# A change to a kernel

A Trainium2 kernel in raw Bass. Each change is traced through the code before it is run; then its result is given, and at the end why.

## The inputs

From the reference program:

~~~python
kernel_name = 'mk_vit_tower_cls_d2_tok_img256_r4_68784e'
~~~

The reference program's inputs, by name, type and shape:

~~~text
x: float32 [128, 1, 96, 96]
cls_tok: float32 [1, 1, 64]
L0_tok_W: float32 [7, 64]
L0_tok_b: float32 [64]
L0_attn_base_phases: float32 [2048, 64]
L0_attn_Wk1: float32 [64, 64]
L0_attn_bk1: float32 [64]
L0_attn_Wk2: float32 [64, 32]
L0_attn_bk2: float32 [32]
L0_attn_Wq1: float32 [64, 64]
L0_attn_bq1: float32 [64]
L0_attn_Wq2: float32 [64, 32]
L0_attn_bq2: float32 [32]
L0_attn_Wvc: float32 [64, 64]
L0_attn_bvc: float32 [64]
L0_attn_Wvp: float32 [64, 64]
L0_attn_bvp: float32 [64]
L0_attn_Wg1: float32 [64, 16]
L0_attn_bg1: float32 [16]
L0_attn_Wg2: float32 [16, 2]
L0_attn_bg2: float32 [2]
L0_attn_ln_g: float32 [64]
L0_attn_ln_b: float32 [64]
L0_attn_Wo: float32 [64, 64]
L0_attn_bo: float32 [64]
L0_ffn_Wg: float32 [8, 64]
L0_ffn_bg: float32 [8]
L0_ffn_W1: float32 [8, 256, 64]
L0_ffn_b1: float32 [8, 256]
L0_ffn_W2: float32 [8, 64, 256]
L0_ffn_b2: float32 [8, 64]
L1_attn_nu_log: float32 [64]
L1_attn_theta_log: float32 [64]
L1_attn_gamma_log: float32 [64]
L1_attn_B_re: float32 [64, 64]
L1_attn_B_im: float32 [64, 64]
L1_attn_C_re: float32 [64, 64]
L1_attn_C_im: float32 [64, 64]
L1_ffn_ln1_w: float32 [64]
L1_ffn_ln2_w: float32 [64]
L1_ffn_wq: float32 [64, 64]
L1_ffn_wk: float32 [32, 64]
L1_ffn_wv: float32 [32, 64]
L1_ffn_wo: float32 [64, 64]
L1_ffn_router_w: float32 [8, 64]
L1_ffn_w1: float32 [8, 170, 64]
L1_ffn_w2: float32 [8, 64, 170]
L1_ffn_w3: float32 [8, 170, 64]
~~~

## The kernel

This version passes the check below. Parts that the changes do not touch are left out, as marked.

~~~python
import numpy as np
import concourse.bass as bass
from concourse import mybir
from contextlib import ExitStack
F32 = mybir.dt.float32
F32R = mybir.dt.float32r
ALU = mybir.AluOpType
ACT = mybir.ActivationFunctionType
AX = mybir.AxisListType
B = 128
D = 64
L = 65
T = 5
NT = L // T
TOK = T * B
HALF = TOK // 2
E = 8
BG = 8
NBG = B // BG
IMG = 96
GRID = 8
# ... lines 22 to 25 left out
def need(eng, sem, value):
    if not isinstance(value, int) or value > 0:
        eng.wait_ge(sem, value)
def take_waits(eng, taken):
    eng.sem_inc(taken, 1)
class Room:
# ... lines 32 to 34 left out
    def sb(self, name, shape, dt=F32):
        return self.ctx.enter_context(self.nc.sbuf_tensor(f"{self.phase}_{name}", shape, dt))
    def ps(self, name, rows, cols):
        banks = -(-cols // 512)
        return self.ctx.enter_context(self.nc.psum_tensor(f"{self.phase}_{name}", [rows, banks * 512], F32))
    def sems(self, names):
        new = [self.nc.alloc_semaphore(f"{self.phase}_{n}") for n in names.split()]
        self.mine += new
        return new
# ... lines 44 to 48 left out
        self.eng, self.sem, self.total, self.k, self.i, self.per = eng, sem, 0, 0, 0, 0
# ... lines 50 to 53 left out
        self.total, self.i, self.k, self.per = self.total + steps * self.per, 0, 0, 0
    def leave_straight(self):
        assert not self.per
        self.total, self.k = self.total + self.k, 0
# ... lines 58 to 69 left out
    chain.link(dve.tensor_reduce(mean, src, axis=AX.X, op=ALU.add))
# ... lines 71 to 73 left out
    chain.link(dve.tensor_reduce(var, sq, axis=AX.X, op=ALU.add))
# ... lines 75 to 89 left out
NH, HD = 4, 16
# ... lines 91 to 97 left out
def columns(widths):
    out, at = {}, 0
# ... lines 100 to 103 left out
def tokenizer(nc, x, dram_early, dram_middle, dram_late, early, middle, late, h, minus_half, nT):
    NR = 32
    CI = 8
    NBUF = 4
    ROUNDS = B // (NBUF * 2 * CI)
    ec, _ = columns(EARLY)
    with ExitStack() as ctx:
        def sb(name, shape, dt=F32):
            return ctx.enter_context(nc.sbuf_tensor(name, shape, dt))
        def sem(name):
            return ctx.enter_context(nc.semaphore(name))
# ... lines 115 to 117 left out
        psY = [ctx.enter_context(nc.psum_tensor(f"ps_rows{k}", [IMG, CI, NR], F32)) for k in range(2)]
# ... lines 119 to 124 left out
        cols_mm, cols_out, tok_mm, tok_out, cls_out, half_set, blank, ones = (
            sem(n) for n in ("cols_mm", "cols_out", "tok_mm", "tok_out", "cls_out", "half_set", "blank", "ones"))
        with nc.Block() as block:
            @block.sync
            def _(sp):
                sp.dma_start(early[:, ec["rowsT"]], dram_early[:, ec["rowsT"]]).then_inc(rows_in, 16)
                def load(n, k):
                    for rows in rows_mm:
                        need(sp, rows, (n - 1) * NBUF + k + 1)
                    at = (n * NBUF + k) * 2 * CI
# ... lines 135 to 210 left out
        sb = Room(nc, ctx, "attention0").sb
# ... lines 212 to 219 left out
def project0(nc, early, c, h, n_all, minus_half, nT, phi, gate_diff):
    with ExitStack() as ctx:
        room = Room(nc, ctx, "project0")
        sb, ps = room.sb, room.ps
# ... lines 224 to 235 left out
        act_taken, = room.sems("act_taken")
# ... lines 237 to 265 left out
                def step(g, ahead):
                    relu(g)
                    if ahead:
                        norm(g + 2)
                    phase(g)
# ... lines 271 to 292 left out
                def step(g, more):
                    act.wait_ge(p_A, g + 1)
                    need(act, p_B, g)
                    act.activation(tanh1[:, :], psA[:, 0:TOK], ACT.Tanh).then_inc(p_tanh1, 1)
                    if more:
                        keep_norm(g + 1)
                    act.wait_ge(p_B, g + 1)
                    need(act, p_abs, g)
                    act.activation(tanh2[:, :], psB[:, 0:TOK], ACT.Tanh, bias=early[:, c["bkq2"]]).then_inc(p_tanh2, 1)
# ... lines 302 to 348 left out
                def step(g, more):
                    gates_first_layer(g)
                    if more:
                        transposes(g + 1)
                    second_layer(g)
                    gates_second_layer(g, more)
                    if more:
                        first_layer(g + 1)
# ... lines 357 to 372 left out
def content0(nc, early, c, nT, phi, gate_diff, gates, cs, cs_diag):
    HB = BG // 2
    with ExitStack() as ctx:
        room = Room(nc, ctx, "content0")
        sb, ps = room.sb, room.ps
        kf, qf = sb("key_feat", [128, BG, L]), sb("query_feat", [128, BG, L])
        nTb = sb("nT_batches", [128, BG, L])
        val, score = sb("values", [128, BG, D]), sb("scores", [128, BG, L])
        ang, turns = sb("ang", [128, L]), sb("turns", [128, L])
        cs_norm, th = sb("cs_norm", [128, L]), sb("gate_tanh", [B, L])
        psV, psS, psO = ps("psV", L, BG * D), ps("psS", L, 1024), ps("psO", D, 1024)
        psV = psV[:, :].rearrange("s (b d) -> s b d", d=D)
        psS = psS[:, :].rearrange("s (k n) -> s k n", k=2)
        psO = psO[:, :].rearrange("d (k n) -> d k n", k=2)
        (c_blank, c_step, c_feat, c_nTb, c_V, c_val, c_S, c_score, c_O, c_out, c_ang, c_cs, c_tanh, c_tab) = room.sems(
            "blank step feat nTb V val S score O out ang cs tanh tab")
        def batches(t, i, rows=slice(0, 64)):
            return t[rows, :].rearrange("p (t b) -> p t b", b=B)[:, :, bass.ds(i * BG, BG)]
        with nc.Block() as block:
# ... lines 392 to 398 left out
            def _(act):
# ... lines 400 to 407 left out
                def values(i):
                    act.wait_ge(c_V, i + 1)
                    need(act, c_O, i)
                    act.copy(val[0:L, :, :], psV[:, :, :]).then_inc(c_val, 1)
# ... lines 412 to 420 left out
            def _(pe):
                def values(i):
                    pe.wait_ge(c_nTb, i + 1)
                    need(pe, c_val, i)
                    for b in range(BG):
                        last = pe.matmul(psV[:, b, :], nTb[:, b, :], early[:, c["wvc"]], start=True, stop=True)
                    last.then_inc(c_V, 1)
                def scores(i):
                    pe.wait_ge(c_feat, i * 2 + 2)
                    need(pe, c_score, i * 2)
                    for b in range(BG):
                        last = pe.matmul(psS[:, b // HB, (b % HB) * L:(b % HB + 1) * L], kf[:, b, :], qf[:, b, :],
                                         start=True, stop=True)
                    last.then_inc(c_S, 1)
# ... lines 435 to 451 left out
            def _(dve):
# ... lines 453 to 461 left out
                dve.tensor_tensor(cs_diag[:, :, :], early[:, c["stack2"]].unsqueeze(1).to_broadcast([128, L, D]),
                                  cs_norm[:, :].unsqueeze(2).to_broadcast([128, L, D]), ALU.mult).then_inc(c_tab, 1)
                def take_norm(i):
                    need(dve, c_V, i)
                    dve.tensor_copy(nTb[:, :, :].rearrange("p b t -> p t b"), batches(nT, i, slice(0, 128))).then_inc(c_nTb, 1)
# ... lines 467 to 474 left out
                def keep_outputs(i):
                    dve.wait_ge(c_O, i + 1)
                    for k in range(2):
                        out = phi[0:64, :].rearrange("p (t b) -> p b t", b=B)[:, bass.ds(i * BG + k * HB, HB), :]
                        last = dve.tensor_copy(out, psO[:, k, 0:HB * L].rearrange("s (b t) -> s b t", t=L))
                    last.then_inc(c_out, 1)
# ... lines 481 to 490 left out
def combine0(nc, early, c, h, n_all, minus_half, nT, content, gates, cs, cs_diag):
    with ExitStack() as ctx:
        room = Room(nc, ctx, "combine0")
        sb, ps = room.sb, room.ps
# ... lines 495 to 500 left out
        psP, psN = ps("psP", 128, TOK), ps("psN", 64, TOK)
        psQ, psC, psW = (ps(name, B, T * D)[:, 0:T * D].rearrange("b (t d) -> b t d", d=D)
                         for name in ("psQ", "psC", "psW"))
        (m_step, m_ones, m_P, m_z, m_Q, m_ct, m_C, m_pos, m_con, m_rstd_asked, m_rstd, m_normed, m_N, m_NT,
         m_W, m_sum, m_h, m_taken) = room.sems(
             "step ones P z Q ct C pos con rstd_asked rstd normed N NT W sum h taken")
        act_taken, = room.sems("act_taken")
        with nc.Block() as block:
# ... lines 509 to 514 left out
            def _(dve):
                chain = Chain(dve, m_step)
                def sums(g):
                    dve.wait_ge(m_P, g + 1)
                    need(dve, m_Q, g)
                    for t in range(T):
                        ins = dve.scalar_tensor_tensor(z[:, t, :], psP[:, t * B:(t + 1) * B],
# ... lines 522 to 525 left out
                        else:
                            ins.then_inc(m_z, 1)
# ... lines 528 to 543 left out
                def residual(g):
# ... lines 545 to 547 left out
                    dve.tensor_tensor(mix2[:, :, :], psW[:, :, :], n_all[:, tile, :], ALU.add).then_inc(m_sum, 1)
                    dve.wait_ge(m_sum, g + 1)
                    dve.tensor_tensor(h[:, tile, :], h[:, tile, :], mix2[:, :, :], ALU.add).then_inc(m_h, 1)
# ... lines 551 to 570 left out
            def _(act):
                def content_tile(g):
                    need(act, m_C, g)
                    take_waits(act, act_taken)
                    act.copy(ct[:, :], content[:, bass.ds(g * TOK, TOK)]).then_inc(m_ct, 1)
                def transposed_norm(g):
                    act.wait_ge(m_N, g + 1)
                    need(act, m_W, g)
                    act.activation(normedT[0:D, :], psN[:, 0:TOK], ACT.Identity, bias=early[0:D, c["lnb"]],
                                   scale=early[0:D, c["lng"]]).then_inc(m_NT, 1)
# ... lines 581 to 589 left out
            def _(pe):
# ... lines 591 to 597 left out
                def streams(g):
# ... lines 599 to 601 left out
                    take_waits(pe, m_taken)
# ... lines 603 to 610 left out
                def projection(g):
                    pe.wait_ge(m_normed, g + 1)
                    need(pe, m_NT, g)
                    take_waits(pe, m_taken)
# ... lines 615 to 636 left out
    for at, (values, place, top) in enumerate(((val, first, m1), (left, second, m2))):
        over = lambda x: x.unsqueeze(2).to_broadcast([B, T, E])
        yield from chain.spread(dve.tensor_reduce(top, values, axis=AX.X, op=ALU.max))
        yield from chain.spread(dve.tensor_tensor(eq, values, over(top), ALU.is_equal))
        yield from chain.spread(dve.tensor_tensor(ranked, eq, descend, ALU.mult))
        yield from chain.spread(dve.tensor_reduce(best, ranked, axis=AX.X, op=ALU.max))
# ... lines 643 to 646 left out
def over_bodies(eng, body, chain=None, per=0):
# ... lines 648 to 665 left out
def moe(nc, layer, late, early, src, resid, out, minus_half):
# ... lines 667 to 676 left out
    col_of, piece_ends, at = {}, [], 0
# ... lines 678 to 697 left out
        for half in range(2):
# ... lines 699 to 705 left out
    with ExitStack() as ctx:
        room = Room(nc, ctx, f"moe{layer}")
        sb, ps = room.sb, room.ps
# ... lines 709 to 723 left out
        MBANKS = 2 - layer
        psM = ps("psM", 128, MBANKS * 512)
        LOGITS_AT = TOK if layer == 0 else 128
        logits_ps = psM[:, LOGITS_AT:LOGITS_AT + 2 * T * E].rearrange("b (t x e) -> b t e x", x=2, e=E)
        (step, w_hi_set, w_lo_set, rstd_asked, rstd, n_set, hi_set, lo_set, T_mm, nTr_set, L_mm,
         L_read, exp_asked, exp_set, routed, up_mm, gate_mm, hid_act, hid_dve, down_mm, y_out, out_mm, scaled_set,
         summed, added, stored, pool_step, act_taken) = room.sems(
# ... lines 731 to 735 left out
        def wait_evicted(eng, g, u):
# ... lines 737 to 740 left out
        def wait_ring(eng, g, u):
# ... lines 742 to 760 left out
        with nc.Block() as block:
            @block.gpsimd
            def _(pool):
# ... lines 764 to 766 left out
                def add_up(g):
                    for t in range(T):
                        pool.wait_ge(scaled_set, g * T + (t + 1))
                        chain.link(pool.tensor_tensor(sum4[:, t, :], scaled[:, t, 0:4 * D], scaled[:, t, 4 * D:8 * D], ALU.add))
                        pool.sem_inc(summed, 1)
# ... lines 772 to 774 left out
                    pool.tensor_tensor(tile, tile, sum1[:, :, :], ALU.add).then_inc(added, 1)
# ... lines 776 to 788 left out
            def _(sp):
                if layer == 1:
                    with sp.Fori(0, NT) as g:
                        sp.wait_ge(added, g + 1)
                        sp.dma_start(out[:, bass.ds(g * T, T), :], resid[:, bass.ds(g * T, T), :]).then_inc(stored, 16)
                    sp.wait_ge(stored, 16 * NT)
            @block.scalar
            def _(act):
# ... lines 797 to 803 left out
                def high_parts(g):
                    act.wait_ge(n_set, g + 1)
                    need(act, T_mm, g * len(TURNS))
                    act.copy(split[:, :, 0:D].bitcast(F32R), nrm[:, :, :]).then_inc(hi_set, 1)
                def keep_transposed(g, slot, part):
                    t0, t1 = TURNS[part]
                    act.wait_ge(T_mm, g * len(TURNS) + (part + 1))
                    take_waits(act, act_taken)
                    act.copy(nTr[slot][:, t0 * B:t1 * B], psM[:, 0:(t1 - t0) * B]).then_inc(nTr_set, 1)
                def exponentials(g):
                    act.wait_ge(exp_asked, g + 1)
                    if layer == 0:
                        act.activation(tiny["ex"][:, :], tiny["diff"][:, :], ACT.Exp).then_inc(exp_set, 1)
                    else:
                        act.activation(small["prob"][:, :, :], small["d"][:, :, :], ACT.Tanh, scale=0.5).then_inc(exp_set, 1)
                def read_y(g, slot, p):
# ... lines 820 to 823 left out
                    if layer == 0:
                        ins = act.activation(dst, psY, ACT.Identity, bias=late[:, c["b2"]][:, p:p + 1])
                    else:
                        ins = act.copy(dst, psY)
                    ins.then_inc(y_out, 1)
# ... lines 829 to 866 left out
            def _(dve):
                chain = Chain(dve, step)
                def norm(g):
# ... lines 870 to 878 left out
                    dve.tensor_scalar(var, var, 1.0 / D, EPS_LN if layer == 0 else EPS_RMS, ALU.mult, ALU.add).then_inc(rstd_asked, 1)
# ... lines 880 to 886 left out
                    dve.tensor_tensor(split[:, :, D:], nrm[:, :, :], split[:, :, 0:D], ALU.subtract).then_inc(lo_set, 1)
# ... lines 888 to 893 left out
                def ask_routing(g):
                    dve.wait_ge(L_mm, g + 1)
                    dve.tensor_reduce(S["val"], logits_ps, axis=AX.X, op=ALU.add).then_inc(L_read, 1)
                    yield
                    dve.wait_ge(L_read, g + 1)
                    if layer == 0:
                        yield from chain.spread(dve.tensor_tensor(S["val"], S["val"],
                                                                  late[:, c["gbias0"]].unsqueeze(1).to_broadcast([B, T, E]), ALU.add))
                        yield from top_two(dve, chain, S["val"], (S["eq"], S["ranked"], S["left"], V["best"], S["first"],
                                           S["second"], V["m1"], V["m2"]), descend, 3e38)
                        dve.tensor_tensor(V["diff"], V["m2"], V["m1"], ALU.subtract).then_inc(exp_asked, 1)
# ... lines 905 to 909 left out
                def end_routing(g):
                    dst = weights[:, bass.ds(g * T, T), :]
                    if layer == 0:
                        dve.wait_ge(exp_set, g + 1)
# ... lines 914 to 918 left out
                        dve.tensor_tensor(dst, S["first"], S["second"], ALU.add).then_inc(routed, 1)
                    else:
# ... lines 921 to 930 left out
                        dve.wait_ge(exp_set, g + 1)
                        yield from chain.spread(dve.tensor_scalar(S["val"], S["prob"], -1.0, 1.0, ALU.mult, ALU.add))
                        yield from chain.spread(dve.reciprocal(S["eq"], S["val"]))
                        yield from chain.spread(dve.scalar_tensor_tensor(S["val"], S["prob"], 1.0, S["eq"], ALU.add, ALU.mult))
# ... lines 935 to 951 left out
                def evict(g, u):
# ... lines 953 to 958 left out
                    elif on_dve[u]:
# ... lines 960 to 962 left out
                        dve.tensor_scalar(hid[hid_of[u]][:, :], psU[u % 4][:, 0:HALF], late[:, c["b1"]][:, k:k + 1],
                                          0.0, ALU.add, ALU.max).then_inc(hid_dve, 1)
# ... lines 965 to 985 left out
                for n, end in enumerate(piece_ends + [NUP + E]):
# ... lines 987 to 992 left out
                    if layer == 0:
                        dve.tensor_tensor(dst, late[:, src_cols], high.bitcast(F32), ALU.subtract).then_inc(w_lo_set, 1)
                    else:
                        dve.scalar_tensor_tensor(dst, late[:, src_cols], late[:, c["ln2"]], high.bitcast(F32),
                                                 ALU.mult, ALU.subtract).then_inc(w_lo_set, 1)
# ... lines 998 to 1008 left out
            def _(pe):
# ... lines 1010 to 1020 left out
                def logits(g, slot):
                    pe.wait_ge(nTr_set, (g + 1) * len(TURNS))
                    need(pe, scaled_set, (g - 1) * T)
                    for t in range(T):
                        at = LOGITS_AT + t * 2 * E
                        last = pe.matmul(psM[:, at:at + 2 * E], nTr[slot][:, t * B:(t + 1) * B], w_gate[:, :], start=True, stop=True)
                    last.then_inc(L_mm, 1)
                def up(g, slot, u, first_tile=False):
                    p, half, chunk = units[u]
                    moving = nTr[slot][:, half * HALF:(half + 1) * HALF]
                    if u == 0 or layer == 1 and half == 1 and units[u - 1][1] == 0:
                        pe.wait_ge(nTr_set, g * len(TURNS) + (half + 1 if layer == 1 else 1))
# ... lines 1033 to 1060 left out
                def token_major(g, slot, t):
# ... lines 1062 to 1064 left out
                    for p in range(PAIRS):
                        at = 512 * (t % MBANKS) + p * 128
# ... lines 1067 to 1099 left out
def recurrence(nc, late, early, h, minus_half):
    c, ec = columns(LATE)[0], columns(EARLY)[0]
    with ExitStack() as ctx:
        room = Room(nc, ctx, "recur")
        sb, ps = room.sb, room.ps
# ... lines 1105 to 1108 left out
        n_tile, nT = sb("n_tile", [B, T, D]), sb("nT", [128, L * B])
# ... lines 1110 to 1112 left out
        psS = [ps(f"psS{k}", 128, B) for k in range(2)]
        (step, exps, ang_set, trig_set, tables, rstd_asked, rstd, n_set, T_mm, nT_set, S_mm, s_set, Y_mm, added, taken, blank) = \
            room.sems("step exps ang_set trig_set tables rstd_asked rstd n_set T_mm nT_set S_mm s_set Y_mm added taken blank")
        ident = early[:, ec["ident"]]
        with nc.Block() as block:
            @block.gpsimd
            def _(pool):
                pool.memset(in_w[64:, :], 0.0).then_inc(blank, 1)
                for g in range(NT):
                    pool.memset(nT[64:, g * TOK:(g + 1) * TOK], 0.0).then_inc(blank, 1)
# ... lines 1123 to 1126 left out
            def _(act):
                act.activation(modulus[:, :], late[:, c["nu"]], ACT.Exp).then_inc(exps, 1)
                act.wait_ge(exps, 1)
                act.activation(modulus[:, :], modulus[:, :], ACT.Exp, scale=-1.0).then_inc(exps, 1)
                act.activation(theta[:, :], late[:, c["theta"]], ACT.Exp).then_inc(exps, 1)
                act.activation(in_w[0:64, :], late[0:64, c["gamma"]], ACT.Exp).then_inc(exps, 1)
                act.wait_ge(ang_set, 1)
                act.activation(trig[:, :], ang[:, :], ACT.Sin).then_inc(trig_set, 1)
                with act.Fori(0, NT) as g:
                    for t in range(T):
                        act.wait_ge(S_mm, g * T + (t + 1))
                        act.copy(s[:, t, :], psS[t % 2][:, 0:B]).then_inc(s_set, 1)
            @block.tensor
            def _(pe):
                def transposes(g):
                    pe.wait_ge(n_set, g + 1)
                    need(pe, nT_set, g)
                    take_waits(pe, taken)
# ... lines 1145 to 1149 left out
                def states(g, more):
# ... lines 1151 to 1153 left out
                    take_waits(pe, taken)
                    enter(g, 0)
                    for t in range(T):
                        need(pe, s_set, g * T + t)
                        pe.matmul(psS[t % 2][:, 0:B], lam[:, :], s[:, (t - 1) % T, :], start=False, stop=True).then_inc(S_mm, 1)
# ... lines 1159 to 1176 left out
            def _(dve):
# ... lines 1178 to 1185 left out
                def keep_transposed(g):
                    dve.wait_ge(T_mm, g + 1)
                    dve.tensor_copy(tiles(nT, g)[0:D, :], psT[:, 0:TOK]).then_inc(nT_set, 1)
                def residual(g):
                    dve.wait_ge(Y_mm, g + 1)
                    tile = h[:, bass.ds(g * T, T), :].rearrange("b t d -> b (t d)")
                    dve.tensor_tensor(tile, tile, psY[:, 0:T * D], ALU.add).then_inc(added, 1)
# ... lines 1193 to 1202 left out
                chain.link(dve.tensor_tensor(trig[:, :], trig[:, :], modulus[:, 0:1].to_broadcast([128, 2]), ALU.mult))
                chain.link(dve.tensor_scalar(lam_part[:, :], late[:, c["rotJ"]], trig[:, 0:1], None, ALU.mult))
                dve.scalar_tensor_tensor(lam[:, :], ident, trig[:, 1:2], lam_part[:, :], ALU.mult, ALU.add).then_inc(tables, 1)
# ... lines 1206 to 1212 left out
                with dve.Fori(0, NT - 2) as g:
# ... lines 1214 to 1220 left out
def attention1(nc, late, early, h, x, minus_half):
    with ExitStack() as ctx:
        sb = Room(nc, ctx, "attention1").sb
        nT, qx, kx = sb("nT", [128, L * B]), sb("queries", [128, L * B]), sb("keys", [128, L * B])
        project1(nc, late, early, h, x, minus_half, nT, qx, kx)
        heads1(nc, late, early, nT, qx, kx)
        output1(nc, late, h, x, nT)
def project1(nc, late, early, h, x, minus_half, nT, qx, kx):
    c, ec = columns(LATE)[0], columns(EARLY)[0]
    with ExitStack() as ctx:
        room = Room(nc, ctx, "project1")
        sb, ps = room.sb, room.ps
# ... lines 1233 to 1235 left out
        (step, rstd_asked, rstd, x_set, rms_asked, rms, n_set, T_mm, nT_set, Q_mm, q_set, K_mm, k_parts_set, F_mm, k_set, taken, blank) = \
            room.sems("step rstd_asked rstd x_set rms_asked rms n_set T_mm nT_set Q_mm q_set K_mm k_parts_set F_mm k_set taken blank")
        act_taken, = room.sems("act_taken")
        with nc.Block() as block:
            @block.gpsimd
            def _(pool):
                for g in range(NT):
                    need(pool, rms, g)
                    pool.memset(nT[D:, g * TOK:(g + 1) * TOK], 0.0).then_inc(blank, 1)
# ... lines 1245 to 1248 left out
            def _(dve):
                chain = Chain(dve, step)
                def norm(g, during_rstd=None, during_rms=None):
                    tile = bass.ds(g * T, T)
# ... lines 1253 to 1259 left out
                    chain.link(dve.tensor_reduce(stats2[:, 1, :], sq[:, :, :], axis=AX.X, op=ALU.add))
                    dve.tensor_scalar(stats2[:, 1, :], stats2[:, 1, :], 1.0 / D, EPS_RMS, ALU.mult, ALU.add).then_inc(rms_asked, 1)
# ... lines 1262 to 1266 left out
                def rotate(g, mm, src, table, dst, done):
# ... lines 1268 to 1270 left out
                    angles = late[:, c[table]][:, bass.ds(g * T, T)].unsqueeze(2).to_broadcast([128, T, B])
                    dve.tensor_tensor(dst.rearrange("p (t b) -> p t b", b=B),
                                      src[:, 0:TOK].rearrange("p (t b) -> p t b", b=B), angles, ALU.mult).then_inc(done, 1)
                def keys(g):
                    rotate(g, K_mm, psK, "ropek", k_parts[:, :], k_parts_set)
                def queries(g):
                    rotate(g, Q_mm, psQ, "ropeq", tiles(qx, g), q_set)
# ... lines 1278 to 1281 left out
                with dve.Fori(0, NT - 2) as g:
                    chain.enter(g, NORM_LINKS + 2)
                    norm(g + 2, lambda: keys(g), lambda: queries(g))
                chain.leave(NT - 2)
                for g in range(NT - 2, NT):
                    keys(g)
                    queries(g)
            @block.scalar
            def _(act):
                def transposed(g):
                    act.wait_ge(T_mm, g + 1)
                    take_waits(act, act_taken)
                    act.activation(tiles(nT, g)[0:D, :], psT[:, 0:TOK], ACT.Copy, scale=late[0:D, c["ln1"]]).then_inc(nT_set, 1)
                def folded(g):
                    act.wait_ge(F_mm, g + 1)
                    take_waits(act, act_taken)
                    act.copy(tiles(kx, g), psF[:, 0:TOK]).then_inc(k_set, 1)
                transposed(0)
                with act.Fori(0, NT - 1) as g:
                    transposed(g + 1)
                    folded(g)
                folded(NT - 1)
            @block.tensor
            def _(pe):
                def transposes(g):
                    pe.wait_ge(n_set, g + 1)
                    need(pe, nT_set, g)
                    take_waits(pe, taken)
                    for t in range(T):
                        last = pe.transpose(psT[:, t * B:(t + 1) * B], n_tile[:, t, :], early[:, ec["ident"]])
                    last.then_inc(T_mm, 1)
                def product(g, psum, w, read, done):
                    pe.wait_ge(nT_set, g + 1)
                    pe.wait_ge(blank, g + 1)
                    need(pe, read, g)
                    take_waits(pe, taken)
                    for at, n in pieces():
                        last = pe.matmul(psum[:, at:at + n], late[:, c[w]], nT[:, bass.ds(g * TOK + at, n)],
                                         start=True, stop=True)
                    last.then_inc(done, 1)
                def fold(g):
                    pe.wait_ge(k_parts_set, g + 1)
                    need(pe, k_set, g)
                    for at, n in pieces():
                        last = pe.matmul(psF[:, at:at + n], late[:, c["fold"]], k_parts[:, at:at + n], start=True, stop=True)
                    last.then_inc(F_mm, 1)
                def step(g, more):
                    product(g, psK, "wkx", k_parts_set, K_mm)
                    if more:
                        transposes(g + 1)
                    product(g, psQ, "wqx", q_set, Q_mm)
                    fold(g)
                transposes(0)
                with pe.Fori(0, NT - 1) as g:
                    step(g, True)
                step(NT - 1, False)
def heads1(nc, late, early, nT, qx, kx):
    c, ec = columns(LATE)[0], columns(EARLY)[0]
    BF16 = mybir.dt.bfloat16
    HL = NH * L
    TQ = L - 1
    QUAD = 4
    NQ = B // QUAD
    PER = BG // QUAD
# ... lines 1346 to 1527 stand in the diff
    c, _ = columns(LATE)
    with ExitStack() as ctx:
        room = Room(nc, ctx, "output1")
        y_tile = [room.sb(f"y_tile{k}", [128, TOK]) for k in range(2)]
        psW = [room.ps(f"psW{k}", B, T * D) for k in range(2)]
        staged, W_mm, x_set, h_set = room.sems("staged W_mm x_set h_set")
        act_taken, = room.sems("act_taken")
        def over_tiles(eng, step):
            step(0, 0)
            step(1, 1)
            with eng.Fori(1, NT // 2) as n:
                step(n * 2, 0)
                step(n * 2 + 1, 1)
            step(NT - 1, 0)
        with nc.Block() as block:
            @block.scalar
            def _(act):
                def stage(g, k):
                    need(act, W_mm, g - 1)
                    take_waits(act, act_taken)
                    act.copy(y_tile[k][:, :], tiles(yT, g)).then_inc(staged, 1)
                over_tiles(act, stage)
            @block.tensor
            def _(pe):
                def project(g, k):
                    pe.wait_ge(staged, g + 1)
                    need(pe, x_set, g - 1)
                    for t in range(T):
                        last = pe.matmul(psW[k][:, t * D:(t + 1) * D], y_tile[k][:, t * B:(t + 1) * B], late[:, c["wo1"]],
                                         start=True, stop=True)
                    last.then_inc(W_mm, 1)
                over_tiles(pe, project)
            @block.vector
            def _(dve):
                def residual(g, k):
                    dve.wait_ge(W_mm, g + 1)
                    xt, ht = (a[:, bass.ds(g * T, T), :].rearrange("b t d -> b (t d)") for a in (x, h))
                    dve.tensor_tensor(xt, xt, psW[k][:, 0:T * D], ALU.add).then_inc(x_set, 1)
                    dve.wait_ge(x_set, g + 1)
                    dve.tensor_tensor(ht, ht, xt, ALU.add).then_inc(h_set, 1)
                over_tiles(dve, residual)
def program(nc, x, early_d, middle_d, late_d, out, phases=99):
    with ExitStack() as ctx:
        def sb(name, shape, dt=F32):
            return ctx.enter_context(nc.sbuf_tensor(name, shape, dt))
        early = sb("early", [128, columns(EARLY)[1]])
        late = sb("late", [128, columns(LATE)[1]])
# ... lines 1575 to 1577 left out
        with nc.sbuf_tensor("middle", [128, columns(MIDDLE)[1]], F32) as middle:
            with nc.sbuf_tensor("attention0_nT", [128, L * B], F32) as nT:
                tokenizer(nc, x, early_d, middle_d, late_d, early, middle, late, h, minus_half, nT)
                if phases > 1:
                    attention0(nc, early, h, n_all, minus_half, nT)
# ... lines 1583 to 1590 left out
def resize_matrix(n):
    scale = n / GRID
    at = (np.arange(GRID) + 0.5) * scale - 0.5
    w = np.maximum(0.0, 1.0 - np.abs(at[:, None] - np.arange(n)[None, :]) / scale)
    return w / w.sum(axis=1, keepdims=True)
# ... lines 1596 to 1602 left out
def shape_constants():
# ... lines 1604 to 1606 left out
    rows = np.concatenate([m2 @ lo2 @ lo1, m2 @ hi2 @ lo1, m1 @ lo1, m1 @ hi1])
    t = np.arange(L)
    is_cos = (np.arange(128) % 64 < 32)[:, None]
    top = (np.arange(128) < 64)[:, None]
    row = np.arange(128)
    s, q = np.meshgrid(t, t, indexing="ij")
    inv = 1.0 / 10000.0 ** (np.arange(0, HD, 2, dtype=np.float32) / HD)
    emb = np.outer(t.astype(np.float32), inv.astype(np.float32))
    emb = np.concatenate([emb, emb], axis=1).T
    swap_sign = np.where(np.arange(HD) < HD // 2, -1.0, 1.0)[:, None]
    rope = np.tile(np.concatenate([np.cos(emb), np.sin(emb) * swap_sign]), (NH, 1))
    J = np.zeros((128, 128))
    J[row[64:], row[:64]], J[row[:64], row[64:]] = -1, 1
    return {
        "rowsT": rows.T, "ident": np.eye(128), "stack2": np.concatenate([np.eye(64)] * 2),
        "quarter": np.where(top, 0.25, 0.0), "half_pi": np.where(top, PI / 2, 0.0),
# ... lines 1623 to 1627 left out
        "c_sign": np.where(top, 1.0, -1.0), "rotJ": J,
        "fold": (row[:, None] // 32 == row[None] // 32) & (row[:, None] % HD == row[None] % HD),
# ... lines 1630 to 1632 left out
def packed(widths, parts):
    cols, total = columns(widths)
    out = np.zeros((128, total), np.float32)
    for name, at in cols.items():
        a = np.asarray(parts[name], np.float32)
        out[:a.shape[0], at] = a.reshape(a.shape[0], -1)
    return out
def laid_out(i):
# ... lines 1641 to 1680 left out
    swap = (np.arange(HD) + HD // 2) % HD
    for name, w, per in (("wqx", f["wq"], 1), ("wkx", f["wk"], 2)):
        cols = []
        for hd in range(NH):
            own = w[(hd // per) * HD:(hd // per + 1) * HD]
            cols += [own, own[swap]]
        p[name] = np.concatenate(cols).T
    p["wv"] = f["wv"].T
    p["wvh"], p["wo1"] = np.zeros((D, NH, 32), np.float32), np.zeros((NH, 32, D), np.float32)
    for hd in range(NH):
        p["wvh"][:, hd, 0:HD] = f["wv"][hd // 2 * HD:(hd // 2 + 1) * HD].T
# ... lines 1692 to 1717 left out
~~~

## The check

Each version is built for the chip and then run in the instruction-level simulator with its race detector on. The run must end, and the outputs must be finite and agree with the reference within bounds. A version can fail by a data race, a semaphore race, a deadlock, NaN or inf, wrong values, a read of memory that it has not written, or a refusal by the build. The simulator fills memory that was never written with NaN and refuses most reads of bytes that still belong to an earlier tile.

## Change 1, to the kernel above

~~~diff
--- before.py
+++ after.py
@@ -1346,182 +1346,155 @@
     with ExitStack() as ctx:
         room = Room(nc, ctx, "heads1")
         sb, ps = room.sb, room.ps
-        qb = [sb(f"queries_b{k}", [128, BG, TQ]) for k in range(2)]
         kb = [sb(f"keys_b{k}", [128, BG, NH, L]) for k in range(2)]
-        nTb = sb("nT_b", [128, BG, L])
         val = [sb(f"values{k}", [128, BG, 2, 32]) for k in range(2)]
-        ones = sb("ones", [128, 32])
-        prob = [sb(f"prob{k}", [128, 2, NH, L]) for k in range(2)]
+        prob = [sb(f"prob{k}", [128, 2 * NH, L]) for k in range(3)]
         probT = [sb(f"probT{k}", [128, 2, NH, 128]) for k in range(2)]
-        top = [sb(f"top{k}", [128, 2, NH]) for k in range(2)]
-        inv = [sb(f"inv{k}", [128, QUAD * TQ]) for k in range(2)]
+        top, total, inv = ([sb(f"{name}{k}", [128, 2 * NH]) for k in range(2)] for name in ("top", "total", "inv"))
         mask, unit = sb("mask", [128, NH, L], BF16), sb("unit", [128, TQ], BF16)
         psS = [ps(f"psS{k}", 128, 1024)[:, :].rearrange("t (b n) -> t b n", b=2)[:, :, 0:HL] for k in range(2)]
         psP = ps("psP", L, 1024)[:, :].rearrange("s (b n) -> s b n", b=2)
         psO, psV = ps("psO", 128, 512), ps("psV", L, 512)[:, 0:BG * 32]
-        (consts, zeroed, kb_set, qb_set, nTb_set, V_mm, val_set, S_mm, top_set, sub_set, exp_set, P_mm, pT_set, O_mm,
-         inv_set, y_set, first_mm, first_set, act_taken) = room.sems(
-            "consts zeroed kb_set qb_set nTb_set V_mm val_set S_mm top_set sub_set exp_set P_mm pT_set O_mm "
-            "inv_set y_set first_mm first_set act_taken")
-        def batches(t, i, rows, times):
-            return t[rows, :].rearrange("p (t b) -> p t b", b=B)[:, times, bass.ds(i * BG, BG)]
-        def over_steps(eng, step):
-            for q in range(4):
-                step(q, q // PER, q, True, q >= 1, q >= 2)
-            with eng.Fori(1, NQ // 4 - 1) as n:
-                for k in range(4):
-                    step(n * 4 + k, n * 2 + k // PER, k, True, True, True)
-            for q in range(NQ - 4, NQ):
-                step(q, q // PER, q % 4, True, True, True)
-            step(NQ, NBG, 0, False, True, True)
-            step(NQ + 1, NBG, 1, False, False, True)
+        (consts, zeroed, kb_set, V_mm, val_set, S_mm, top_set, sub_set, exp_set, total_set, inv_set, prob_set, P_mm, pT_set,
+         O_mm, y_set, first_mm, first_set) = room.sems(
+            "consts zeroed kb_set V_mm val_set S_mm top_set sub_set exp_set total_set inv_set prob_set P_mm pT_set "
+            "O_mm y_set first_mm first_set")
+        def by_token(t):
+            return t[:, :].rearrange("p (t b) -> p t b", b=B)
+        def over_keys(per_row):
+            return per_row.unsqueeze(2).to_broadcast([128, per_row.shape[1], L])
         with nc.Block() as block:
             @block.gpsimd
             def _(pool):
-                def keys(i, k):
+                def keys(i):
                     need(pool, S_mm, (i - 1) * PER)
                     for hd in range(NH):
                         rows = slice(32 * hd, 32 * hd + 32)
-                        ins = pool.tensor_copy(kb[k][rows, :, hd, :].rearrange("p b t -> p t b"),
-                                               batches(kx, i, rows, slice(0, L)))
+                        ins = pool.tensor_copy(kb[i % 2][rows, :, hd, :].rearrange("p b t -> p t b"),
+                                               by_token(kx)[rows, :, i * BG:(i + 1) * BG])
                     ins.then_inc(kb_set, 1)
                     pool.wait_ge(kb_set, i + 1)
-                for k in range(2):
-                    pool.memset(kb[k][:, :, :, :], 0.0).then_inc(zeroed, 1)
-                    pool.wait_ge(zeroed, k + 1)
-                    keys(k, k)
-                with pool.Fori(1, NBG // 2) as n:
-                    keys(n * 2, 0)
-                    keys(n * 2 + 1, 1)
+                for i in range(NBG):
+                    if i < 2:
+                        pool.memset(kb[i][:, :, :, :], 0.0).then_inc(zeroed, 1)
+                        pool.wait_ge(zeroed, i + 1)
+                    keys(i)
             @block.tensor
             def _(pe):
-                def scores(q, i, k):
-                    group = k // PER
-                    if k % PER == 0:
-                        pe.wait_ge(qb_set, i + 1)
-                        pe.wait_ge(kb_set, i + 1)
+                def scores(q):
+                    i = q // PER
+                    pe.wait_ge(kb_set, i + 1)
                     need(pe, sub_set, q - 1)
                     for pair in range(2):
                         for j in range(2):
-                            pe.matmul(psS[k % 2][64 * j:64 * j + 64, pair, :], unit[:, :],
+                            pe.matmul(psS[q % 2][64 * j:64 * j + 64, pair, :], unit[:, :],
                                       mask[:, :, :].rearrange("t h s -> t (h s)"), start=True, stop=False)
                         for j in range(2):
-                            b = QUAD * (k % PER) + 2 * pair + j
-                            last = pe.matmul(psS[k % 2][64 * j:64 * j + 64, pair, :], qb[group][:, b, :],
-                                             kb[group][:, b, :, :].rearrange("p h s -> p (h s)"), start=False, stop=True)
+                            b = QUAD * q + 2 * pair + j
+                            last = pe.matmul(psS[q % 2][64 * j:64 * j + 64, pair, :], by_token(qx)[:, 1:, b],
+                                             kb[i % 2][:, b % BG, :, :].rearrange("p h s -> p (h s)"), start=False, stop=True)
                     last.then_inc(S_mm, 1)
-                def turn(q, k):
-                    pe.wait_ge(exp_set, q + 1)
+                def turn(q):
+                    pe.wait_ge(prob_set, q + 1)
                     need(pe, pT_set, q * 2)
                     for pair in range(2):
                         for hd in range(NH):
-                            last = pe.transpose(psP[:, pair, hd * 128:(hd + 1) * 128], prob[k % 2][:, pair, hd, :],
+                            last = pe.transpose(psP[:, pair, hd * 128:(hd + 1) * 128], prob[q % 3][:, pair * NH + hd, :],
                                                 early[:, ec["ident"]])
                         last.then_inc(P_mm, 1)
-                def values(q, i, k):
-                    group = k // PER
-                    if k % PER == 0:
-                        pe.wait_ge(val_set, i + 1)
+                def values(q):
+                    i = q // PER
+                    pe.wait_ge(val_set, i + 1)
                     need(pe, y_set, q)
                     for pair in range(2):
                         pe.wait_ge(pT_set, q * 2 + (pair + 1))
                         for j in range(2):
                             b = 2 * pair + j
+                            at = b * TQ
                             for hd in range(NH):
-                                pe.matmul(psO[32 * hd:32 * hd + 32, b * TQ:(b + 1) * TQ],
-                                          val[group][:, QUAD * (k % PER) + b, hd // 2, :],
-                                          probT[k % 2][:, pair, hd, j * TQ:(j + 1) * TQ], start=True, stop=True)
-                        for hd in range(NH):
-                            last = pe.matmul(psO[32 * hd:32 * hd + 32, 256 + pair * 128:256 + (pair + 1) * 128], ones[:, :],
-                                             probT[k % 2][:, pair, hd, :], start=True, stop=True)
+                                last = pe.matmul(psO[32 * hd:32 * hd + 32, at:at + TQ],
+                                                 val[i % 2][:, QUAD * (q % PER) + b, hd // 2, :],
+                                                 probT[q % 2][:, pair, hd, j * TQ:(j + 1) * TQ], start=True, stop=True)
                     last.then_inc(O_mm, 1)
-                def values_projected(i, k):
-                    pe.wait_ge(nTb_set, i + 1)
+                def values_projected(i):
                     need(pe, val_set, i)
                     for b in range(BG):
-                        last = pe.matmul(psV[:, b * 32:(b + 1) * 32], nTb[:, b, :], late[:, c["wv"]], start=True, stop=True)
+                        last = pe.matmul(psV[:, b * 32:(b + 1) * 32], by_token(nT)[:, :, i * BG + b], late[:, c["wv"]],
+                                         start=True, stop=True)
                     last.then_inc(V_mm, 1)
-                def step(q, i, k, new, turned, summed):
-                    if new:
-                        scores(q, i, k)
-                    if turned:
-                        turn(q - 1, (k - 1) % 4)
-                    if new and k % PER == 1:
-                        values_projected(i, k // PER)
-                    if summed:
-                        values(q - 2, i - 1, (k - 2) % 4)
-                pe.wait_ge(consts, 7)
-                over_steps(pe, step)
+                pe.wait_ge(consts, 6)
+                for q in range(NQ + 3):
+                    if q < NQ:
+                        scores(q)
+                    if 2 <= q < NQ + 2:
+                        turn(q - 2)
+                    if q < NQ and q % PER == 0:
+                        values_projected(q // PER)
+                    if q >= 3:
+                        values(q - 3)
                 pe.wait_ge(y_set, NQ)
                 pe.matmul(psO[:, 0:B], late[:, c["wvh"]], nT[:, 0:B], start=True, stop=True).then_inc(first_mm, 1)
             @block.vector
             def _(dve):
                 dve.tensor_copy(mask[:, :, :], late[:, c["mask1"]].unsqueeze(1).to_broadcast([128, NH, L])).then_inc(consts, 1)
                 dve.tensor_copy(unit[:, :], early[:, ec["ident"]][:, 0:TQ]).then_inc(consts, 1)
-                dve.memset(ones[:, :], 1.0).then_inc(consts, 1)
                 for k in range(2):
                     dve.memset(val[k][:, :, :, :], 0.0).then_inc(consts, 1)
                     dve.memset(probT[k][64:, :, :, :], 0.0).then_inc(consts, 1)
-                def less_maximum(q, k):
+                def less_maximum(q):
                     dve.wait_ge(S_mm, q + 1)
-                    view = psS[k % 2].rearrange("t b (h s) -> t b h s", s=L)
-                    need(dve, P_mm, (q - 1) * 2)
-                    dve.tensor_reduce(top[k % 2][:, :, :], view, axis=AX.X, op=ALU.max).then_inc(top_set, 1)
+                    view = psS[q % 2].rearrange("t b (h s) -> t b h s", s=L)
+                    need(dve, P_mm, (q - 2) * 2)
+                    dve.tensor_reduce(top[q % 2][:, :].rearrange("t (b h) -> t b h", b=2), view, axis=AX.X,
+                                      op=ALU.max).then_inc(top_set, 1)
                     dve.wait_ge(top_set, q + 1)
                     for pair in range(2):
-                        ins = dve.tensor_tensor(prob[k % 2][:, pair, :, :], view[:, pair],
-                                                top[k % 2][:, pair, :].unsqueeze(2).to_broadcast([128, NH, L]), ALU.subtract)
+                        heads = slice(pair * NH, (pair + 1) * NH)
+                        ins = dve.tensor_tensor(prob[q % 3][:, heads, :], view[:, pair], over_keys(top[q % 2][:, heads]),
+                                                ALU.subtract)
                     ins.then_inc(sub_set, 1)
-                def divide(q, k):
-                    dve.wait_ge(O_mm, q + 1)
-                    dve.reciprocal(inv[k % 2][:, :], psO[:, 256:]).then_inc(inv_set, 1)
+                def normalise(q):
+                    dve.wait_ge(exp_set, q + 1)
+                    dve.tensor_reduce(total[q % 2][:, :], prob[q % 3][:, :, :], axis=AX.X, op=ALU.add).then_inc(total_set, 1)
+                    dve.wait_ge(total_set, q + 1)
+                    dve.reciprocal(inv[q % 2][:, :], total[q % 2][:, :]).then_inc(inv_set, 1)
                     dve.wait_ge(inv_set, q + 1)
-                    into = nT[:, :].rearrange("p (t b) -> p b t", b=B)[:, bass.ds(q * QUAD, QUAD), 1:]
-                    dve.tensor_tensor(into, psO[:, 0:256].rearrange("p (b t) -> p b t", t=TQ),
-                                      inv[k % 2][:, :].rearrange("p (b t) -> p b t", t=TQ), ALU.mult).then_inc(y_set, 1)
-                def step(q, i, k, new, turned, summed):
-                    if new:
-                        less_maximum(q, k)
-                    if summed:
-                        divide(q - 2, (k - 2) % 4)
-                over_steps(dve, step)
+                    dve.tensor_tensor(prob[q % 3][:, :, :], prob[q % 3][:, :, :], over_keys(inv[q % 2][:, :]),
+                                      ALU.mult).then_inc(prob_set, 1)
+                for q in range(NQ + 1):
+                    if q < NQ:
+                        less_maximum(q)
+                    if q >= 1:
+                        normalise(q - 1)
             @block.scalar
             def _(act):
-                def transposed_norm(i, k):
-                    need(act, V_mm, i)
-                    take_waits(act, act_taken)
-                    act.copy(nTb[:, :, :].rearrange("p b t -> p t b"), batches(nT, i, slice(0, 128), slice(0, L))).then_inc(nTb_set, 1)
-                def queries(i, k):
-                    need(act, S_mm, (i - 1) * PER)
-                    take_waits(act, act_taken)
-                    act.copy(qb[k][:, :, :].rearrange("p b t -> p t b"), batches(qx, i, slice(0, 128), slice(1, L))).then_inc(qb_set, 1)
-                def keep_values(i, k):
+                def keep_values(i):
                     act.wait_ge(V_mm, i + 1)
                     need(act, O_mm, (i - 1) * PER)
-                    act.copy(val[k][0:L, :, :, 0:HD].rearrange("s b g d -> s (b g) d"),
+                    act.copy(val[i % 2][0:L, :, :, 0:HD].rearrange("s b g d -> s (b g) d"),
                              psV.rearrange("s (n d) -> s n d", d=HD)).then_inc(val_set, 1)
-                def exponential(q, k):
+                def exponential(q):
                     act.wait_ge(sub_set, q + 1)
-                    act.activation(prob[k % 2][:, :, :, :], prob[k % 2][:, :, :, :], ACT.Exp).then_inc(exp_set, 1)
-                def keep_turned(q, k):
+                    act.activation(prob[q % 3][:, :, :], prob[q % 3][:, :, :], ACT.Exp).then_inc(exp_set, 1)
+                def keep_turned(q):
                     need(act, O_mm, q - 1)
                     for pair in range(2):
                         act.wait_ge(P_mm, q * 2 + (pair + 1))
-                        act.copy(probT[k % 2][0:L, pair, :, :].rearrange("s h t -> s (h t)"), psP[:, pair, :]).then_inc(pT_set, 1)
-                def step(q, i, k, new, turned, summed):
-                    if new and k % PER == 0:
-                        transposed_norm(i, k // PER)
-                    if new and k % PER == 1 and not (isinstance(i, int) and i + 1 == NBG):
-                        queries(i + 1, 1 - k // PER)
-                    if turned:
-                        keep_turned(q - 1, (k - 1) % 4)
-                    if new:
-                        exponential(q, k)
-                    if new and k % PER == 1:
-                        keep_values(i, k // PER)
-                act.wait_ge(consts, 7)
-                queries(0, 0)
-                over_steps(act, step)
+                        act.copy(probT[q % 2][0:L, pair, :, :].rearrange("s h t -> s (h t)"), psP[:, pair, :]).then_inc(pT_set, 1)
+                def keep_outputs(q):
+                    act.wait_ge(O_mm, q + 1)
+                    into = nT[:, :].rearrange("p (t b) -> p b t", b=B)[:, q * QUAD:(q + 1) * QUAD, 1:]
+                    act.copy(into, psO[:, 0:QUAD * TQ].rearrange("p (b t) -> p b t", t=TQ)).then_inc(y_set, 1)
+                act.wait_ge(consts, 6)
+                for q in range(NQ + 4):
+                    if q >= 4:
+                        keep_outputs(q - 4)
+                    if 2 <= q < NQ + 2:
+                        keep_turned(q - 2)
+                    if q < NQ:
+                        exponential(q)
+                        if q % PER == 0:
+                            keep_values(q // PER)
                 act.wait_ge(first_mm, 1)
                 act.copy(nT[:, 0:B], psO[:, 0:B]).then_inc(first_set, 1)
 def output1(nc, late, h, x, yT):
~~~

### Trace

1. Hunk list, all inside `heads1`.
   - Buffers: `qb`, `nTb` and `ones` go. `prob` becomes three of [128, 8, 65]. `top`, `total` and `inv` are pairs of [128, 8].
   - Semaphores: `qb_set`, `nTb_set` and `act_taken` go; `total_set`, `inv_set` and `prob_set` serve the division.
   - Helpers: `by_token` and `over_keys` replace `batches` and `over_steps`.
   - Pool: unrolled `keys(i)`.
   - PE: scores read `qx` directly, `turn` waits on `prob_set`, `values` loses the ones products, `values_projected` reads `nT` directly.
   - DVE: subtraction over three `prob` slots, new `normalise`.
   - ACT: new `keep_outputs` writes `nT`; the two staging copies go.

2. Names, space, constants. The unpacking lists 18 names and the string has 18. SBUF shrinks: 4096 (`qb`) + 2080 (`nTb`) + 128 (`ones`) bytes per partition leave and `inv` shrinks, while `prob` adds 2080. PSUM stays at 4 + 2 + 1 + 1 = 8 banks. `consts` gets 1 + 1 + 2·2 = 6 increments, matching both `wait_ge(consts, 6)`.

3. Does Pool overwrite `kb` too early? `need(pool, S_mm, (i - 1) * PER)`: for i=2, slot 0 was read by scores 0 and 1, and the wait is S_mm ≥ 2. For i=15 the wait is 28, covering scores 26 and 27 of group 13. The memsets happen only at i=0 and 1, each followed by its `zeroed` wait. Shapes on both sides are [32, 65, 8].

4. Scores. `by_token(qx)[:, 1:, b]` is [128, 64] with step 128; the last b is 4·31+3 = 127. It is an SBUF operand with partitions in dim 0, legal for TensorE. `qx` was filled in `project1`, an earlier block. `kb[i % 2][:, b % BG]` gives 4..7 for odd q. Slot `psS[q % 2]` was last read by subtraction q-2, and `need(pe, sub_set, q - 1)` covers it. The mask product with start=True fills each 64-partition half first, then start=False accumulates. By the Trainium skill's PSUM page, bits are cleared per bank × quadrant written, so the j=1 start does not clear j=0.

5. `prob` with three slots. `less_maximum(q)` writes slot q%3, last used by q-3. `need(dve, P_mm, (q - 2) * 2)`: q=3 waits for 2, both increments of turn(0); q=31 waits for 58, turns 0 to 28. ACT's exponential waits for `sub_set` q+1, and `normalise` waits for `exp_set` q+1, so the in-place chain is subtract, exp, multiply, transpose, each with its wait.

6. `top`, `total`, `inv` within DVE. The PSUM reduce is followed by `wait_ge(top_set, q + 1)`, the sum by `total_set`, and the reciprocal by `inv_set`, so each same-engine read after write has the wait the Trainium skill's Vector page asks for. Can `reciprocal(q)` overwrite `inv[q % 2]` while multiply q-2 still reads it? For q<31, `less_maximum(q+1)` comes first and waits for P_mm 2(q-1), hence turn(q-2), hence `prob_set` q-1. For q=31 that call is absent. There `exp_set` 32 comes from ACT iteration 31, whose `keep_turned(29)` first waits for P_mm 60, hence prob_set 30, which is multiply 29. The tail is ordered too.

7. Shapes of the division. `over_keys(inv[...][:, :])` is [128, 8, 65], as is `prob`. `top` viewed as [128, 2, 4] matches the reduced view. All 128 partitions of `psS` are written. Partitions are query rows, so summing over keys gives the softmax denominator directly. The largest term is exp(0)=1, so no sum is zero.

8. `turn` and `values`. `need(pe, pT_set, q * 2)` frees `psP`, and its two pair regions sit in different banks, so ACT copying pair 0 while PE fills pair 1 does not collide. `keep_turned(q)` needs O_mm q-1, covering values(q-2) on `probT[q % 2]`. Rows 65 and up of `probT` are zero from the memset, row 64 is overwritten after `consts`, and the unused `val` columns are zero. `values` writes `psO` columns 0 to 255 on all four 32-row groups, after `y_set` q, which is the previous reader's completion.

9. `nT` is now both source and destination. Could `keep_outputs(q)` overwrite tokens that `values_projected` still needs? The projection for group i reads batches 8i..8i+7. `keep_outputs(2i)` waits for O_mm 2i+1, whose `values` waited for `val_set` i+1, itself after V_mm i+1. Later projections read other batches, hence other bytes. The old version likewise had an `nT` reader and writer on disjoint interleaved batches. The final matmul reads only token 0, which `1:` never touches, and ACT overwrites it after `first_mm`. Rows 64 and up were zeroed in `project1`.

10. `val` slots: `need(act, O_mm, (i - 1) * PER)` for i=2 is 2, so values 0 and 1 are done. `psV` is guarded by `need(pe, val_set, i)` and V_mm.

11. Does the loop order deadlock? The tight place is ACT iteration 4: keep_outputs(0), keep_turned(2), exponential(4), then keep_values(2) waiting for O_mm 2.
   - O_mm 2 comes from values(1) in PE iteration 4, after scores(4), turn(2) and values_projected(2).
   - scores(4) needs sub_set 3. turn(2) needs prob_set 3 (DVE iteration 3) and pT_set 4 (keep_turned(1), ACT iteration 3).
   - values_projected(2) needs val_set 2 from ACT iteration 2. values(1) needs y_set 1, posted by keep_outputs(0) at the start of ACT iteration 4, and pT_set 4, already posted.
   - keep_outputs(0) needs O_mm 1 from PE iteration 3, and exponential(4) needs sub_set 5, which waits only for P_mm 4 from PE iteration 3.

   The general even q repeats this with the same offsets. No cycle.

12. Start and tail. values(0) at PE iteration 3 needs pT_set 2 from ACT iteration 2. At the end: turn(31) at 33, values(31) at 34 needing y_set 31 from keep_outputs(30) in ACT iteration 34, which waits for O_mm 31 from PE 33. keep_outputs(31) at 35 gives y_set 32, releasing the last matmul. `range(NQ + 3)` and `range(NQ + 4)` are exact.

13. The removed `take_waits` calls stood with copies at loop-register addresses. Every address here is a Python integer, and each wait is its own `wait_ge` before the instruction, so no ordering leaves with them.

14. Forecast: no fault is found. The riskiest new access is the in-place use of `nT` by `keep_outputs` beside direct projection reads, closed by `act.wait_ge(O_mm, q + 1)` through `pe.wait_ge(val_set, i + 1)`. The remaining doubt lies in unseen builder limits for the strided stationary operands.

Verdict before the run: it passes the check (chance of passing: 90 in 100).

### Result

The version passed the check. It also gave the right result on a Trainium2 chip.

## Why change 1 passed

A near version failed with a data race:

~~~text
PsumBankConflict: PSUM bank conflict (core 0): Activation READ(heads1_psO) and the earlier PE WRITE(heads1_psO) both use PSUM bank 6, partitions 0-31, and nothing orders them: the earlier instruction is PE instruction #3212 and engine Activation is only synchronized with PE instructions through #3199.
Prior Instruction I-5016 :  PE Matmult out=[dt.float32@heads1_psO_set+192:[[512, 32], [1, 64]]] in=[dt.float32@heads1_probT0_set+576:[[1024, 128], [1, 64]], dt.float32@heads1_values1_set+192:[[512, 128], [1, 32]]] start_tensor_calc=True stop_tensor_calc=True tile_size=(128, 32) tile_position=(0, 0) 
[cut]
~~~

From that version to this one:

~~~diff
--- before.py
+++ after.py
@@ -1406,10 +1406,10 @@
                     i = q // PER
                     pe.wait_ge(val_set, i + 1)
-                    need(pe, y_set, q - 1)
+                    need(pe, y_set, q)
                     for pair in range(2):
                         pe.wait_ge(pT_set, q * 2 + (pair + 1))
                         for j in range(2):
                             b = 2 * pair + j
-                            at = (q % 2) * QUAD * TQ + b * TQ
+                            at = b * TQ
                             for hd in range(NH):
                                 last = pe.matmul(psO[32 * hd:32 * hd + 32, at:at + TQ],
@@ -1485,8 +1485,9 @@
                     act.wait_ge(O_mm, q + 1)
                     into = nT[:, :].rearrange("p (t b) -> p b t", b=B)[:, q * QUAD:(q + 1) * QUAD, 1:]
-                    half = psO[:, (q % 2) * QUAD * TQ:(q % 2 + 1) * QUAD * TQ]
-                    act.copy(into, half.rearrange("p (b t) -> p b t", t=TQ)).then_inc(y_set, 1)
+                    act.copy(into, psO[:, 0:QUAD * TQ].rearrange("p (b t) -> p b t", t=TQ)).then_inc(y_set, 1)
                 act.wait_ge(consts, 6)
                 for q in range(NQ + 4):
+                    if q >= 4:
+                        keep_outputs(q - 4)
                     if 2 <= q < NQ + 2:
                         keep_turned(q - 2)
@@ -1495,6 +1496,4 @@
                         if q % PER == 0:
                             keep_values(q // PER)
-                    if q >= 4:
-                        keep_outputs(q - 4)
                 act.wait_ge(first_mm, 1)
                 act.copy(nT[:, 0:B], psO[:, 0:B]).then_inc(first_set, 1)
~~~

The place most easily broken is `psO`, one PSUM bank that PE fills and ACT now drains. `values(q)` has `need(pe, y_set, q)` ahead of its first product, so it writes only after `keep_outputs(q - 1)` has finished reading. `keep_outputs(q)` begins with `act.wait_ge(O_mm, q + 1)`. The two engines therefore alternate on the bank.

The near version had `need(pe, y_set, q - 1)` and halves chosen by `(q % 2) * QUAD * TQ`. The bytes were disjoint, but both 256-column halves lie in bank 6. Its message names the PE write at `heads1_psO_set+192`, which is b = 3 of the even half, with head 0 on partitions 0-31. ACT was synchronized only through #3199. The write #3212 fits the thirteenth of the next 16 products, so the ACT read is likely the odd half of the preceding q.

The deciding rule, in the message and in the Trainium skill's PSUM page, is that two engines must be ordered per bank and quadrant, not per address.

The stricter wait also needs `keep_outputs(q - 4)` ahead of `keep_values` in the ACT iteration; this version puts it at the head. With it at the end, `keep_values(2)` in iteration 4 would wait for O_mm 2, `values(1)` for y_set 1, and that for the later `keep_outputs(0)`: a deadlock by the code, not run.

The trace in hindsight. The forecast was right. Step 8 decided it: `values` writes `psO` only after y_set q, "the previous reader's completion". Steps 11 and 12 covered the order that this wait requires, and their y_set and O_mm counts recompute correctly.

Step 11 has one false phrase, "sub_set 5, which waits only for P_mm 4": `dve.wait_ge(S_mm, q + 1)` also requires S_mm 5, from `scores(4)` in PE iteration 4. Those products wait only for sub_set 3 and kb_set 3, so no cycle results.

Step 14 put the greatest risk in `nT`, while the near version failed in `psO`. Its open doubt about strided stationary operands is settled by the build and the chip run. Step 13 says where the removed `take_waits` calls stood, which the diff shows, but not why they were there.

To carry over. When a change moves the reader of a PSUM tile to another engine or splits one bank into alternating halves, check that writer and reader are ordered per bank and quadrant, disjoint columns included. Then check that the stricter wait is posted early enough in the reader's loop to avoid a cycle.
